# A change to a kernel

A Trainium2 kernel in raw Bass. Each change is traced through the code before it is run; then its result is given, and at the end why.

## The inputs

From the reference program:

~~~python
kernel_name = 'mk_conv_preact_d2_conv_nchw512_r4_e65bf3'
~~~

The reference program's inputs, by name, type and shape:

~~~text
x: float32 [32, 128, 56, 56]
L0_conv_w_offset: float32 [3, 1, 3]
L0_conv_w_deform: float32 [1, 1, 3]
L0_conv_b_deform: float32 [1]
L1_conv_k1_w: float32 [64, 128]
L1_conv_k1_b: float32 [64]
L1_conv_k1_g: float32 [64]
L1_conv_k1_be: float32 [64]
L1_conv_k1_m: float32 [64]
L1_conv_k1_v: float32 [64]
L1_conv_k2_w: float32 [64, 64]
L1_conv_k2_b: float32 [64]
L1_conv_k2_g: float32 [64]
L1_conv_k2_be: float32 [64]
L1_conv_k2_m: float32 [64]
L1_conv_k2_v: float32 [64]
L1_conv_q1_w: float32 [64, 128]
L1_conv_q1_b: float32 [64]
L1_conv_q1_g: float32 [64]
L1_conv_q1_be: float32 [64]
L1_conv_q1_m: float32 [64]
L1_conv_q1_v: float32 [64]
L1_conv_q2_w: float32 [64, 64]
L1_conv_q2_b: float32 [64]
L1_conv_q2_g: float32 [64]
L1_conv_q2_be: float32 [64]
L1_conv_q2_m: float32 [64]
L1_conv_q2_v: float32 [64]
L1_conv_v_w: float32 [64, 128]
L1_conv_v_b: float32 [64]
L1_conv_w_w: float32 [128, 64]
L1_conv_w_b: float32 [128]
~~~

## The kernel

This version passes the check below. Parts that the changes do not touch are left out, as marked.

~~~python
from contextlib import ExitStack
import concourse.bass as bass
from concourse import mybir
F32 = mybir.dt.float32
F32R = mybir.dt.float32r
I32 = mybir.dt.int32
ALU = mybir.AluOpType
ACT = mybir.ActivationFunctionType
P = 128
NIMG = 32
ROUND = 4
ROUNDS = (NIMG - 4) // ROUND
H = W = 56
HALO = 4
HD = 64
GN = 4
EPS = 1e-5
NEG = -1e30
LN3 = 1.0986122886681098
TAPS = 3
UNITS = 7
STRIPS = 7
SIDE = 8
UPIX = SIDE * SIDE
SPIX = UNITS * UPIX
CHUNKS = 8
BLOCKS = 8
PROWS = H + 2 * HALO
BPIX = PROWS * SIDE
PAIRS = 4
KEYS = 4 * UPIX
TILES = 25
BATCH = 448
RAWPIX = PROWS * W
RAWS = 4
RING = 5
EPAIRS = (TILES + 1) // 2
ESTRIPS = 4
BTYPES = 5
SCALE, TRANSPOSE, CONTEXT, FINAL = 1, 3, 5, 6
G_SLOT = [-11, -6, -4, 1, 3, 7, 10]
V_SLOT = [-8, -7, -4, -1, 3, 6, 10, 13]
STATS = {-11: (0, 1), 0: (2, 3), 7: (4, 5), 8: (6,)}
LOAD = 10
CH = dict(aggr=10, c1=11, d1=12, c2=14, d3=15, p3=15, c3=19, d4=20, a4=21, p4=21, d6=24,
          a6=24, d7=25, p7=25, c4=26, d9=27, p9=28, c5=29, d11=30, p11=30, pw=32, c6=33, d13=34,
          pb=36)
CHAIN_READS = ((2, "d1"), (4, "d3"), (7, "d4"), (11, "d9"), (13, "d11"), (16, "d13"))
N_DG, N_PG, N_CG, N_AG = 16, 33 + 4 + 9, 6, 4
def half_tile(h):
    return divmod(h, UNITS)
def last_tile(s):
    return (UNITS * s + UNITS - 1) // 2
def special(t):
    return t < TILES - 1 and half_tile(2 * t)[0] != half_tile(2 * t + 1)[0]
class Image:
    def __init__(self, offset, register=None):
        self.offset, self.register = offset, register
    def __add__(self, n):
        return Image(self.offset + n, self.register)
    def exists(self):
        return self.register is not None or 0 <= self.offset < NIMG
    def parity(self):
        return self.offset % 2
    def index(self):
        return self.offset if self.register is None else self.register * ROUND + self.offset
class Event:
    def __init__(self, sem, per, step=1):
        self.sem, self.per, self.step = sem, per, step
        self.before, self.here = 0, 0
    def next(self, n=1):
        self.here += n
        return self.sem
    def count(self, m, k):
        return max(0, m.offset // self.step * self.per + k - self.before)
    def end_part(self, rounds):
        self.before += self.here * rounds
        self.here = 0
def lagged(n, t, lag):
    return (n, t - lag) if t >= lag else (n + -1, t - lag + TILES)
def slots(first, last, drain=0, register=None):
    for o in range(first, last + 1):
        for t in range(TILES):
            yield Image(o, register), t
    for t in range(drain):
        yield Image(last + 1, register), t
def build(nc, x, par, w1, w2, wv, wo, bo, bv, wg, out):
    with ExitStack() as ctx:
        def sb(name, shape, dt=F32):
            return ctx.enter_context(nc.sbuf_tensor(name, shape, dt))
        def sem(name):
            return ctx.enter_context(nc.semaphore(name))
        ident = sb("ident", [P, P])
        ones = sb("ones", [P, P])
# ... lines 95 to 114 left out
        bn_t = sb("bn_t", [P, 2])
# ... lines 116 to 127 left out
        wvoT = sb("wvoT", [P, P])
# ... lines 129 to 133 left out
        wvox = sb("wvox", [P, 2, P])
        b1x = sb("b1x", [P, 2])
        yb_row = sb("yb_row", [P, P])
        xb_diag = sb("xb_diag", [P, P])
# ... lines 138 to 140 left out
        bias = sb("bias", [P, 2, 3, BTYPES, P])
        hid = sb("hid", [P, SPIX])
        qq = sb("qq", [P, TILES, P])
        kk = sb("kk", [P, BLOCKS, BPIX])
# ... lines 145 to 159 left out
        ps_s = [ctx.enter_context(nc.psum_tensor(f"ps_s{i}", [P, 512], F32)) for i in range(2)]
        ps_t = [ctx.enter_context(nc.psum_tensor(f"ps_t{i}", [P, 512], F32)) for i in range(2)]
        ps_o = [ctx.enter_context(nc.psum_tensor(f"ps_o{i}", [P, 512], F32)) for i in range(2)]
        ps_p = ctx.enter_context(nc.psum_tensor("ps_p", [P, 512], F32))
        ps_v = ctx.enter_context(nc.psum_tensor("ps_v", [P, 512], F32))
        def strip_of(m, s):
            return raw[:, m.offset % RAWS, HALO * W:(HALO + H) * W].rearrange(
                "p (r c) -> p r c", c=W)[:, :, SIDE * s:SIDE * (s + 1)]
# ... lines 168 to 172 left out
        a_zero = sem("a_zero")
# ... lines 174 to 179 left out
        N_ID = 2
        N_IOTA = N_ID + 1 + 4
        N_BAND = N_IOTA + 3 + 4
        events = []
        def event(name, per, step=1):
            events.append(Event(sem(name), per, step))
            return events[-1]
        x_in = [event("x_in0", 16, 2), event("x_in1", 16, 2)]
        stored = [event("stored0", 16, 2), event("stored1", 16, 2)]
        s_done = event("s_done", TILES)
# ... lines 190 to 199 left out
        qk_ps = event("qk_ps", STRIPS)
        q_done = event("q_done", STRIPS)
        k_done = event("k_done", STRIPS)
        k_copied = [event("k_copied0", 16 * 10), event("k_copied1", 16 * 3)]
        v_ps = event("v_ps", 2 * PAIRS)
# ... lines 205 to 207 left out
        bs_done = event("bs_done", UNITS)
        dg, pg, cg, ag = event("dg", N_DG), event("pg", N_PG), event("cg", N_CG), event("ag", N_AG)
        K_COPIES = [1, 1, 3, 1, 3, 1, 3]
        def copies(g):
            return 16 * sum(K_COPIES[i] for i in range(g % 2, g + 1, 2))
        def items_at(n, t):
            for m, rel in ((n, t), (n + 1, t - TILES)):
                if m.exists():
                    yield m, rel
        def chain_at(n, t):
            for m, rel in ((n + 3, t - TILES), (n + 2, t), (n + 1, t + TILES)):
                if m.exists():
                    yield m, rel
        D, SQ, VE, R, T0, PL, POS, ZS, EX, GATE, RG, M1, AV, D1, SQ1, VE1, R1, BM, M1G = (
            0, 1, 2, 3, 4, 5, 6, 9, 10, 11, 12, 13, 14, 15, 16, 17, 18, 19, 20)
        X_A, X_B, Y_A, Y_B = 24, 28, 32, 36
        def col(c, n=1):
            return g1[:, c:c + n]
        def images(first, last, drain=0, register=None):
            with nc.Block() as block:
                @block.sync
                def _(sp):
                    sp.dma_start(par_s[:], par.rearrange("p (a b) -> p a b", a=2)).then_inc(in_par, 16)
                    sp.dma_start(wg_s[:], wg.partition_broadcast(P)).then_inc(in_par, 16)
                    def weights():
                        sp.wait_ge(v_zero, 1)
                        for s, d in ((w1_s[:], w1), (w2_s[0:HD, 0:HD], w2[0:HD, :]), (w2_s[HD:P, HD:P], w2[HD:P, :]),
                                     (wv_s[:], wv), (wo_s[:], wo), (bo_s[:], bo), (bv_s[:], bv)):
                            sp.dma_start(s, d).then_inc(in_w, 16)
                    def load(m):
                        sp.wait_ge(stored[m.parity()].sem, stored[m.parity()].count(m + -4, 16))
                        sp.wait_ge(x_in[m.parity()].sem, x_in[m.parity()].count(m + -2, 16))
                        sp.dma_start(raw[:, m.offset % RAWS, HALO * W:(HALO + H) * W],
                                     x[m.index(), :, :]).then_inc(x_in[m.parity()].next(16), 16)
                    def store(m):
                        sp.wait_ge(o_done.sem, o_done.count(m, STRIPS))
                        sp.dma_start(out[m.index(), :, :],
                                     raw[:, m.offset % RAWS, HALO * W:(HALO + H) * W]
                                     ).then_inc(stored[m.parity()].next(16), 16)
                    def keys(m, g):
                        copied = k_copied[g % 2]
                        sp.wait_ge(k_done.sem, k_done.count(m, g + 1))
                        sp.wait_ge(copied.sem, copied.count(m, copies(g - 2) if g >= 2 else 0))
                        blocks = slice(g, g + 1 if g < STRIPS - 1 else g + 2)
                        sp.dma_start(kk[HD:P, blocks, 0:BPIX - UPIX],
                                     kk[0:HD, blocks, UPIX:BPIX]).then_inc(copied.next(16), 16)
                        if g >= 2 and g % 2 == 0:
                            s = g - 2
                            sp.dma_start(ksp[0:HD, s // 2, :, :],
                                         kk[0:HD, s:s + 2, BPIX - 2 * UPIX:BPIX]).then_inc(copied.next(16), 16)
                            sp.dma_start(ksp[HD:P, s // 2, :, :],
                                         kk[0:HD, s + 1:s + 3, 0:2 * UPIX]).then_inc(copied.next(16), 16)
                    def values(m, s):
                        sp.wait_ge(v_done.sem, v_done.count(m, s + 3))
                        sp.wait_ge(v_copied.sem, v_copied.count(m, 32 * (s // 2)))
                        sp.dma_start(v[0:HD, s, :, :], v[HD:P, s - 1, :, :]).then_inc(v_copied.next(16), 16)
                        sp.dma_start(v[HD:P, s, :, :], v[0:HD, s + 1, :, :]).then_inc(v_copied.next(16), 16)
                    def slot(n, t):
                        if t == LOAD and (n + 3).exists():
                            load(n + 3)
                            if n.offset == first:
                                weights()
                        m, k = lagged(n, t, FINAL)
                        if k == TILES - 1 and m.exists():
                            store(m)
                        for m, rel in items_at(n, t):
                            for g, at in enumerate(G_SLOT):
                                if rel == at + 2:
                                    keys(m, g)
                            for s in (1, 3, 5):
                                if rel == V_SLOT[s + 2] + 1:
                                    values(m, s)
# ... lines 280 to 284 left out
                def _(pe):
                    def scores(n, t):
# ... lines 287 to 300 left out
                        nc.tensor.matmul(ps_s[i][:, 0:KEYS].rearrange("p (s h k) -> p h s k", s=2, h=2), qq[:, t, :],
                                         window.rearrange("p h (s k) -> p h s k", s=2),
                                         start=True, stop=True).then_inc(s_done.next(), 1)
                    def transposed(n, t):
                        j = t // 2
                        o = ps_t[(EPAIRS * n.parity() + j) % 2]
                        pe.wait_ge(n_done.sem, n_done.count(n, t + 1))
                        if t % 2 == 0:
                            pe.wait_ge(eT_done.sem, eT_done.count(n, j - 1))
                        base = KEYS * (t % 2)
                        for i in range(2):
                            last = nc.tensor.transpose(
                                o[:, base:base + KEYS].rearrange("p (a s k) -> p s a k", a=2, s=2)[:, i],
                                e[:, t % RING, P * i:P * (i + 1)], ident[:])
                        last.then_inc(t_done.next(), 1)
                    def context(n, t):
                        pe.wait_ge(eT_done.sem, eT_done.count(n, t // 2 + 1))
                        for h in (2 * t, 2 * t + 1):
                            s, u = half_tile(h)
                            if s == STRIPS:
                                continue
                            if u == 0:
                                pe.wait_ge(o_done.sem, o_done.count(n, s - 1))
                                if s % 2 == 0:
                                    pe.wait_ge(v_done.sem, v_done.count(n, s + 2))
                                else:
                                    pe.wait_ge(v_copied.sem, v_copied.count(n, 32 * (s // 2 + 1)))
                            o = ps_o[(STRIPS * n.parity() + s) % 2]
                            for c in ([u] if u < UNITS - 1 else [u, u + 1]):
                                a, b = max(0, 2 * c - 1), min(2 * UNITS, 2 * c + 1)
                                base = 2 * UNITS * (s % ESTRIPS)
                                last = nc.tensor.matmul(
                                    o[:, UPIX * max(0, c - 1):UPIX * min(UNITS, c + 1)], v[:, s, c, :],
                                    eT[:, UPIX * (base + a):UPIX * (base + b)], start=(c == 0),
                                    stop=(c == CHUNKS - 1), skip_group_check=True)
                        last.then_inc(c_done.next(), 1)
                    def hidden(m, g):
                        if g == 0:
                            pe.wait_ge(dg.sem, dg.count(m, 14))
                            pe.wait_ge(pg.sem, pg.count(m, 37))
                        pe.wait_ge(q_done.sem, q_done.count(m, g))
                        pe.wait_ge(k_done.sem, k_done.count(m, g))
                        nc.tensor.matmul(ps_p[:, 0:SPIX].rearrange("p (r c) -> p r c", c=SIDE), w1x[:, m.parity(), :],
                                         strip_of(m, g), start=True, stop=True).then_inc(h_ps.next(), 1)
                    def query_and_key(m, g):
                        pe.wait_ge(h_done.sem, h_done.count(m, g + 1))
                        nc.tensor.matmul(ps_p[:, 0:SPIX], w2T[:], hid[:], start=True,
                                         stop=True).then_inc(qk_ps.next(), 1)
                    def values(m, b):
                        i = b // 2
                        pe.wait_ge(v_done.sem, v_done.count(m, b))
                        pe.wait_ge(xb_done.sem, xb_done.count(m, 2 * i + 2))
                        held = [k for k, at in CHAIN_READS if CH[at] < V_SLOT[b]]
                        if held and (m + 2).exists():
                            pe.wait_ge(dg.sem, dg.count(m + 2, max(held)))
                        if (m + 1).exists():
                            held = [k for k, at in CHAIN_READS if CH[at] < V_SLOT[b] + TILES]
                            pe.wait_ge(dg.sem, dg.count(m + 1, max(held, default=0)))
                        held = [k for k, at in CHAIN_READS if CH[at] < V_SLOT[b] + 2 * TILES]
                        pe.wait_ge(dg.sem, dg.count(m, max(held)))
                        for j in range(4):
                            last = nc.tensor.matmul(ps_v[:, P * j:P * (j + 1)], xb[:, i, 4 * (b % 2) + j, :, :].rearrange("p h k -> p (h k)"),
                                                    wvox[:, m.parity(), :], start=True, stop=True)
                        last.then_inc(v_ps.next(), 1)
                    def chain(m, at):
                        if at in (CH["c1"], CH["c2"], CH["c3"], CH["c4"], CH["c5"], CH["c6"]):
                            banks = sum(v_at <= at - TILES for v_at in V_SLOT)
                            if banks:
                                pe.wait_ge(v_done.sem, v_done.count(m + -1, banks))
                            else:
                                banks = sum(v_at <= at for v_at in V_SLOT)
                                pe.wait_ge(v_done.sem, v_done.count(m + -2, banks))
                        def avg(k, src, ready, to):
                            pe.wait_ge(dg.sem, dg.count(m, ready))
                            nc.tensor.matmul(ps_v[:, to:to + 1], group_avg[:], src, start=True,
                                             stop=True).then_inc(cg.next(), 1)
                        if at == CH["c1"]:
                            pe.wait_ge(g_const, N_BAND)
                            avg(1, st[:, 0:1], 1, 0)
                        if at == CH["c2"]:
                            avg(2, col(SQ), 3, 1)
                        if at == CH["c3"]:
                            pe.wait_ge(pg.sem, pg.count(m, 7))
                            for k in range(TAPS):
                                nc.tensor.matmul(ps_v[:, 4 + k:5 + k], conv[:, k, :], col(PL), start=True, stop=True)
                            nc.tensor.matmul(ps_v[:, 8:8 + P], ones[:], diag[:], start=True, stop=True).then_inc(cg.next(), 1)
                        if at == CH["c4"]:
                            pe.wait_ge(pg.sem, pg.count(m, 20))
                            nc.tensor.matmul(ps_v[:, 2:3], group_avg[:], col(M1), start=True, stop=True).then_inc(cg.next(), 1)
                        if at == CH["c5"]:
                            avg(5, col(SQ1), 12, 3)
                        if at == CH["c6"]:
                            pe.wait_ge(pg.sem, pg.count(m, 37))
                            nc.tensor.matmul(ps_v[:, 0:1], w1T[:], col(Y_B + m.parity()), start=True, stop=True)
                            nc.tensor.matmul(ps_v[:, P:2 * P], yb_row[:], wvoT[:], start=True, stop=True)
                            nc.tensor.matmul(ps_v[:, 2 * P:3 * P], ones[:], xb_diag[:], start=True,
                                             stop=True).then_inc(cg.next(), 1)
                    def tables(t):
                        if t == CH["c2"] + 1:
                            pe.wait_ge(g_const, N_ID)
                            pe.wait_ge(v_w, 3)
                            nc.tensor.transpose(ps_p[:, 0:P], w1_s[:], ident[:])
                            nc.tensor.transpose(ps_p[:, P:2 * P], w2_s[:], ident[:])
                            nc.tensor.transpose(ps_p[:, 2 * P:3 * P], wo_s[:], ident[:]).then_inc(t_w, 1)
                        if t == CH["c3"] - 1:
                            pe.wait_ge(v_tab, 3)
                            pe.wait_ge(dg.sem, dg.count(Image(0), 4))
                            nc.tensor.matmul(ps_v[:, 0:P], wv_s[0:HD, :], woT[0:HD, :], start=True, stop=True)
                            nc.tensor.matmul(ps_v[:, P:2 * P], bv_row[0:HD, :], woT[0:HD, :], start=True,
                                             stop=True).then_inc(t_vo, 1)
                        if t == CH["c3"]:
                            pe.wait_ge(v_w, 12)
                            pe.wait_ge(v_tab, 5)
                    def slot(n, t):
                        if n.offset == first + 1:
                            tables(t)
                        if n.exists():
                            scores(n, t)
                        m, k = lagged(n, t, TRANSPOSE)
                        if m.exists():
                            transposed(m, k)
                        for m, rel in items_at(n, t):
                            for g, at in enumerate(G_SLOT):
                                if rel == at:
                                    hidden(m, g)
                                if rel == at + 1:
                                    query_and_key(m, g)
                            if rel in V_SLOT:
                                values(m, V_SLOT.index(rel))
                        m, k = lagged(n, t, CONTEXT)
                        if m.exists():
                            context(m, k)
                        for m, at in chain_at(n, t):
                            chain(m, at)
                    for n, t in slots(first, last, drain, register):
                        slot(n, t)
                @block.scalar
                def _(act):
                    act.wait_ge(v_zero, 2)
                    for to in (qq[:].rearrange("p a b -> p (a b)"), kk[:].rearrange("p a b -> p (a b)"),
                               xb[:].rearrange("p a b c d -> p (a b c d)")):
                        nc.scalar.activation(to, zero[:].to_broadcast([P, to.shape[1]]),
                                             ACT.Copy).then_inc(a_zero, 1)
                    act.wait_ge(g_zs, 1)
                    act.wait_ge(a_zero, 1)
                    def exponentials(n, t):
                        i = t % RING
                        act.wait_ge(z_done.sem, z_done.count(n, t + 1))
                        act.wait_ge(rz_done.sem, rz_done.count(n, t + 1 - RING))
                        nc.scalar.activation(e[:, i, :], e[:, i, :], ACT.Exp, bias=zmin[:, i:i + 1], scale=-1.0,
                                             accum_out=zs[:, i:i + 1]).then_inc(e_done.next(), 1)
                    def copy(n, j):
                        last = min(2 * j + 1, TILES - 1)
                        act.wait_ge(t_done.sem, t_done.count(n, last + 1))
                        h = 4 * j
                        s = half_tile(h)[0]
                        if s >= ESTRIPS:
                            act.wait_ge(c_done.sem, c_done.count(n, 2 * j + 2 - ESTRIPS * UNITS // 2))
                        else:
                            act.wait_ge(c_done.sem, c_done.count(n + -1, min(TILES, 2 * j + 2 + ESTRIPS * UNITS // 2)))
                        base = 2 * UPIX * (h % (ESTRIPS * UNITS))
                        size = 4 * 2 * UPIX if last == 2 * j + 1 else 2 * UPIX
                        nc.scalar.activation(eT[:, base:base + size], ps_t[(EPAIRS * n.parity() + j) % 2][:, 0:size],
                                             ACT.Copy).then_inc(eT_done.next(), 1)
                    def queries(m, g):
                        act.wait_ge(qk_ps.sem, qk_ps.count(m, g + 1))
                        act.wait_ge(s_done.sem, s_done.count(m + -1, last_tile(g) + 1))
                        src = ps_p[0:HD, 0:SPIX].rearrange("p (u k) -> p u k", k=UPIX)
                        first = UNITS * g // 2
                        for b in range(2):
                            units = range((b + g) % 2, UNITS, 2)
                            at = (UNITS * g + units[0]) // 2
                            last = nc.scalar.activation(
                                qq[HD * b:HD * (b + 1), at:at + len(units), UPIX * b:UPIX * (b + 1)],
                                src[:, units[0]:UNITS:2, :], ACT.Relu, bias=bn_t[0:HD, 1:2])
                        last.then_inc(q_done.next(), 1)
                    def slot(n, t):
                        if n.exists():
                            exponentials(n, t)
                        m, k = lagged(n, t, TRANSPOSE)
                        if m.exists() and (k % 2 == 1 or k == TILES - 1):
                            copy(m, k // 2)
                        for m, rel in items_at(n, t):
                            for g, at in enumerate(G_SLOT):
                                if rel == at:
                                    act.wait_ge(h_ps.sem, h_ps.count(m, g + 1))
                                    act.wait_ge(qk_ps.sem, qk_ps.count(m, g))
                                    nc.scalar.activation(hid[:], ps_p[:, 0:SPIX], ACT.Relu,
                                                         bias=b1x[:, m.parity():m.parity() + 1]).then_inc(h_done.next(), 1)
                                if rel == at + 1:
                                    queries(m, g)
                        for m, at in chain_at(n, t):
                            if at == CH["a4"]:
                                act.wait_ge(dg.sem, dg.count(m, 6))
                                act.wait_ge(pg.sem, pg.count((m + -1), 13))
                                for k in range(TAPS):
                                    nc.scalar.activation(hats[:, k, 0, :], iota_f[:], ACT.Abs, bias=col(POS + k),
                                                         scale=-1.0).then_inc(ag.next(), 1)
                            if at == CH["a6"]:
                                act.wait_ge(dg.sem, dg.count(m, 8))
                                nc.scalar.activation(col(EX), col(ZS), ACT.Exp, bias=nbd[:, 0:1],
                                                     scale=-1.0).then_inc(ag.next(), 1)
                    for n, t in slots(first, last, drain, register):
                        slot(n, t)
                @block.gpsimd
                def _(gp):
                    n = [0]
                    def done(instruction):
                        n[0] += 1
                        instruction.then_inc(g_const, 1)
                        gp.wait_ge(g_const, n[0])
# ... lines 512 to 532 left out
                    def bn(instruction):
                        k[0] += 1
                        instruction.then_inc(g_bn, 1)
                        gp.wait_ge(g_bn, k[0])
# ... lines 537 to 548 left out
                    gp.memset(zs[:], 1.0).then_inc(g_zs, 1)
                    gp.wait_ge(a_zero, 3)
                    def chain(m, at):
                        def steps(first, *instructions):
                            for i, make in enumerate(instructions):
                                gp.wait_ge(pg.sem, pg.count(m, first + i))
                                make().then_inc(pg.next(), 1)
                        def rsqrt(to, ve, t):
                            return (lambda: gp.tensor_tensor(to, ve, mhalf[:, 0:1], ALU.pow),
                                    lambda: gp.tensor_tensor(t, to, to, ALU.mult),
                                    lambda: gp.tensor_tensor(t, t, ve, ALU.mult),
                                    lambda: gp.tensor_scalar(t, t, -0.5, 1.5, ALU.mult, ALU.add),
                                    lambda: gp.tensor_tensor(to, to, t, ALU.mult))
# ... lines 562 to 568 left out
                            def tap(k):
                                far, hat = hats[:, k, 0, :], hats[:, k, 1, :]
                                return (lambda: gp.tensor_scalar(hat, far, -1.0, 1.0, ALU.mult, ALU.add),
                                        lambda: gp.tensor_scalar(hat, hat, 0.0, wg_s[:, 9 + k:10 + k], ALU.max, ALU.mult))
# ... lines 573 to 575 left out
                        if at == CH["p7"]:
                            gp.wait_ge(dg.sem, dg.count(m, 10))
                            gp.wait_ge(o_done.sem, o_done.count(m + -4, STRIPS))
                            a = col(X_A + m.offset % RAWS)
                            steps(15,
# ... lines 581 to 588 left out
                        if at == CH["p9"]:
                            gp.wait_ge(dg.sem, dg.count(m, 11))
                            steps(23,
                                  lambda: gp.tensor_tensor(col(BM), col(D1), col(M1), ALU.subtract),
                                  lambda: gp.tensor_tensor(col(BM), col(BM), col(M1G), ALU.subtract),
                                  lambda: gp.tensor_tensor(col(X_B + m.parity()), bo_s[:], col(M1G), ALU.subtract))
                        if at == CH["p11"]:
                            gp.wait_ge(dg.sem, dg.count(m, 13))
                            steps(26, *rsqrt(col(R1), col(VE1), col(T0)),
                                  lambda: gp.tensor_tensor(col(Y_A + m.parity()), col(X_A + m.offset % RAWS), col(R1),
                                                           ALU.mult),
                                  lambda: gp.tensor_tensor(col(Y_B + m.parity()), col(BM), col(R1), ALU.mult))
                        if at == CH["pw"]:
                            i = m.parity()
                            gp.wait_ge(h_ps.sem, h_ps.count(m + -2, STRIPS))
                            gp.wait_ge(v_ps.sem, v_ps.count(m + -2, 2 * PAIRS))
                            gp.wait_ge(cg.sem, cg.count(m + -1, 6))
                            steps(33,
                                  lambda: gp.tensor_scalar(w1x[:, i, :], w1T[:], col(Y_A + i), None, ALU.mult),
                                  lambda: gp.tensor_scalar(wvox[:, i, :], wvoT[:], col(Y_A + i), None, ALU.mult),
                                  lambda: gp.tensor_scalar(yb_row[:], ones[:], col(Y_B + i), None, ALU.mult),
                                  lambda: gp.tensor_scalar(xb_diag[:], ident[:], col(X_B + i), None, ALU.mult))
                        if at in range(CH["pb"], CH["pb"] + 3):
                            i, c = m.parity(), at - CH["pb"]
                            if c == 0:
                                gp.wait_ge(dg.sem, dg.count(m, 16))
                                gp.wait_ge(v_done.sem, v_done.count(m + -2, 2 * PAIRS))
                            wide = [P, 3, P]
                            steps(37 + 3 * c,
                                  lambda: gp.tensor_tensor(btmp[:], d_row[:].unsqueeze(1).to_broadcast(wide),
                                                           inside[:, c, :].unsqueeze(2).to_broadcast(wide), ALU.mult),
                                  lambda: gp.tensor_tensor(bias[:, i, c, 0:BTYPES:BTYPES - 1, :], btmp[:, 0:3:2, :],
                                                           r_row[:].unsqueeze(1).to_broadcast([P, 2, P]), ALU.add),
                                  lambda: gp.tensor_tensor(bias[:, i, c, 1:4, :], btmp[:, 1:2, :].to_broadcast(wide),
                                                           r_row[:].unsqueeze(1).to_broadcast(wide), ALU.add))
                    def spread(m, b):
                        i, half = divmod(b, 2)
                        if b == 0:
                            gp.wait_ge(x_in[m.parity()].sem, x_in[m.parity()].count(m, 16))
                        gp.wait_ge(v_ps.sem, v_ps.count(m + -1, 2 * i + 2))
                        first = HALO if b == 0 else 0
                        last = HALO if b == BLOCKS - 1 else SIDE
                        src = raw[:, m.offset % RAWS, :].rearrange("p (n r c) -> p n r c", r=SIDE, c=W)
                        at = SIDE * b - HALO
                        gp.tensor_copy(
                            xb[:, i, :, half, :].rearrange("p n (r c) -> p n r c", c=SIDE)[:, :, :, first:last],
                            src[:, :, :, at + first:at + last]).then_inc(xb_done.next(), 1)
                    def slot(n, t):
                        for m, at in chain_at(n, t):
                            chain(m, at)
                        for m, rel in items_at(n, t):
                            for b in range(BLOCKS):
                                if rel == V_SLOT[b // 2 * 2] - 4 + b % 2:
                                    spread(m, b)
                    for n, t in slots(first, last, drain, register):
                        slot(n, t)
                @block.vector
                def _(dve):
                    nc.vector.memset(w2_s[:], 0.0).then_inc(v_zero, 1)
                    nc.vector.memset(zero[:], 0.0).then_inc(v_zero, 1)
                    nc.vector.memset(raw[:, :, 0:HALO * W], 0.0)
                    nc.vector.memset(raw[:, :, (HALO + H) * W:], 0.0).then_inc(v_zero, 1)
                    nc.vector.memset(inside[:], 1.0).then_inc(v_edge, 1)
                    dve.wait_ge(g_const, N_ID)
                    dve.wait_ge(v_edge, 1)
                    flat = junk[:].rearrange("p (h r c) -> p h r c", h=2, r=SIDE)
                    eye = ident[:].rearrange("p (h r c) -> p h r c", h=2, r=SIDE)
                    n = 1
                    for k, (hs, rs, cs) in enumerate(((slice(0, 1), slice(0, SIDE), slice(0, HALO)),
                                                      (slice(1, 2), slice(0, SIDE), slice(HALO, SIDE)),
                                                      (slice(0, 2), slice(0, HALO), slice(0, SIDE)),
                                                      (slice(0, 2), slice(HALO, SIDE), slice(0, SIDE)))):
# ... lines 661 to 681 left out
                    def made(instruction):
                        steps[0] += 1
                        instruction.then_inc(v_mask, 1)
                        dve.wait_ge(v_mask, steps[0])
# ... lines 686 to 706 left out
                    def cross(k, a, op):
                        for i in range(2):
                            rows = a[:, 0, SIDE * i:SIDE * (i + 1)].unsqueeze(1).unsqueeze(3).to_broadcast(outer)
                            columns = a[:, 1, :].rearrange("p (h c) -> p h c", h=2).unsqueeze(2).to_broadcast(outer)
                            to = cells[:, k, P * i:P * (i + 1)].rearrange("p (h r c) -> p h r c", h=2, r=SIDE)
                            nc.vector.tensor_tensor(to, rows, columns, op).then_inc(v_mask, 1)
                            steps[0] += 1
                    cross(0, within, ALU.mult)
# ... lines 715 to 723 left out
                    def tables(t):
                        if t == CH["d1"] + 1:
                            dve.wait_ge(g_bn, 12)
                            dve.wait_ge(in_w, 7 * 16)
                            nc.vector.tensor_scalar(w1_s[:], w1_s[:], bn_s[:, 0:1], None, ALU.mult).then_inc(v_w, 1)
                            nc.vector.tensor_scalar(w2_s[:], w2_s[:], bn_s[:, 1:2], None, ALU.mult).then_inc(v_w, 1)
                            nc.vector.tensor_scalar(bv_row[:], ones[:], bv_s[:, 0:1], None, ALU.mult).then_inc(v_w, 1)
                        if t == CH["d3"] + 1:
                            dve.wait_ge(g_const, N_BAND)
# ... lines 733 to 735 left out
                            for j in (1, 2):
                                dve.wait_ge(v_w, 3 + 3 * j)
                                for k in range(TAPS):
                                    nc.vector.scalar_tensor_tensor(conv[:, k, :], band[:, j, :],
                                                                   wg_s[:, 3 * k + j:3 * k + j + 1], conv[:, k, :],
                                                                   ALU.mult, ALU.add).then_inc(v_w, 1)
                            dve.wait_ge(t_w, 1)
                            nc.vector.tensor_copy(w1T[:], ps_p[:, 0:P]).then_inc(v_tab, 1)
                            nc.vector.tensor_copy(w2T[:], ps_p[:, P:2 * P]).then_inc(v_tab, 1)
                            nc.vector.tensor_copy(woT[:], ps_p[:, 2 * P:3 * P]).then_inc(v_tab, 1)
                        if t == CH["d3"] + 2:
                            dve.wait_ge(t_vo, 1)
                            nc.vector.tensor_copy(wvoT[:], ps_v[:, 0:P]).then_inc(v_tab, 1)
                            nc.vector.tensor_copy(wobv[:], ps_v[:, P:2 * P]).then_inc(v_tab, 1)
                            dve.wait_ge(v_tab, 5)
                    def masked(n, t):
                        i = t % RING
                        dve.wait_ge(s_done.sem, s_done.count(n, t + 1))
                        dve.wait_ge(t_done.sem, t_done.count(n, t + 1 - RING))
                        dve.wait_ge(e_done.sem, e_done.count(n, t + 1 - RING))
                        nc.vector.tensor_tensor_reduce(
                            e[:, i, :], ps_s[(TILES * n.parity() + t) % 2][:, 0:KEYS],
                            mask[:].rearrange("p s h a b -> p (s h a b)"), scale=-1.0, scalar=3e38,
                            op0=ALU.add, op1=ALU.min, accum_out=zmin[:, i:i + 1]).then_inc(z_done.next(), 1)
                    def reciprocals(n, t):
                        i = t % RING
                        dve.wait_ge(e_done.sem, e_done.count(n, t + 1))
                        nc.vector.reciprocal(rz[:, i:i + 1], zs[:, i:i + 1]).then_inc(rz_done.next(), 1)
                    def scaled(n, t):
                        i = t % RING
                        dve.wait_ge(rz_done.sem, rz_done.count(n, t + 1))
                        nc.vector.tensor_scalar(e[:, i, :], e[:, i, :], rz[:, i:i + 1], None,
                                                ALU.mult).then_inc(n_done.next(), 1)
                    def final(n, s):
                        dve.wait_ge(c_done.sem, c_done.count(n, last_tile(s) + 1))
                        to = strip_of(n, s)
                        nc.vector.scalar_tensor_tensor(
                            to, to, col(X_A + n.offset % RAWS),
                            ps_o[(STRIPS * n.parity() + s) % 2][:, 0:SPIX].rearrange("p (r c) -> p r c", c=SIDE),
                            ALU.mult, ALU.add).then_inc(o_done.next(), 1)
                    def keys(m, g):
                        dve.wait_ge(a_zero, 3)
                        dve.wait_ge(qk_ps.sem, qk_ps.count(m, g + 1))
                        dve.wait_ge(s_done.sem, s_done.count(m + -1, last_tile(min(g + 1, STRIPS - 1)) + 1))
                        a = kk[0:HD, g, HALO * SIDE + HALO:HALO * SIDE + HALO + 1]
                        to = bass.AP(a.tensor, a.offset, [list(a.ap[0]), [BPIX - HALO, 2], [SIDE, H], [1, HALO]])
                        src = ps_p[HD:P, 0:SPIX].rearrange("p (r h c) -> p h r c", h=2, c=HALO)
                        nc.vector.tensor_scalar(to, src, bn_t[HD:P, 1:2], 0.0, ALU.add,
                                                ALU.max).then_inc(k_done.next(), 1)
                    def values(m, b):
                        i = b // 2
                        dve.wait_ge(v_ps.sem, v_ps.count(m, b + 1))
                        if b % 2 == 0:
                            dve.wait_ge(c_done.sem, c_done.count(m + -1, last_tile(min(2 * i + 1, STRIPS - 1)) + 1))
                        if b == 0:
                            dve.wait_ge(pg.sem, pg.count(m, N_PG))
                        side = 0 if i == 0 else 2 if i == PAIRS - 1 else 1
                        nc.vector.tensor_tensor(v[:, 2 * i, 4 * (b % 2):4 * (b % 2) + 4, :],
                                                ps_v[:].rearrange("p (a b) -> p a b", b=P),
                                                bias[:, m.parity(), side, b % 2:b % 2 + 4, :],
                                                ALU.add).then_inc(v_done.next(), 1)
                    def chain(m, at):
                        def step(k, instruction):
                            instruction.then_inc(dg.next(), 1)
                            dve.wait_ge(dg.sem, dg.count(m, k))
                        for u in STATS.get(at, ()):
                            if u == 0:
                                dve.wait_ge(x_in[m.parity()].sem, x_in[m.parity()].count(m, 16))
                                dve.wait_ge(dg.sem, dg.count(m + -1, 1))
                            first = HALO * W + BATCH * u
                            nc.vector.bn_stats(stats[:, u, :], raw[:, m.offset % RAWS, first:first + BATCH]
                                               ).then_inc(bs_done.next(), 1)
                        if at == CH["aggr"]:
                            dve.wait_ge(bs_done.sem, bs_done.count(m, UNITS))
                            dve.wait_ge(dg.sem, dg.count(m, 0))
                            step(1, nc.vector.bn_aggr(st[:], stats[:].rearrange("p a b -> p (a b)")))
                        if at == CH["d1"]:
                            dve.wait_ge(cg.sem, cg.count(m, 1))
                            step(2, nc.vector.tensor_tensor(col(D), st[:, 0:1], ps_v[:, 0:1], ALU.subtract))
                            step(3, nc.vector.scalar_tensor_tensor(col(SQ), col(D), col(D), st[:, 1:2],
                                                                   ALU.mult, ALU.add))
                        if at == CH["d3"]:
                            dve.wait_ge(cg.sem, cg.count(m, 2))
                            step(4, nc.vector.tensor_scalar(col(VE), ps_v[:, 1:2], EPS, None, ALU.add))
                        if at == CH["d4"]:
                            dve.wait_ge(cg.sem, cg.count(m, 3))
                            step(5, nc.vector.tensor_tensor(col(POS, 3), ps_v[:, 4:7], base_f[:], ALU.add))
                            step(6, nc.vector.tensor_scalar(col(POS, 3), col(POS, 3), 0.0, P - 1.0, ALU.max, ALU.min))
                            step(7, nc.vector.tensor_copy(pooled_row[:], ps_v[:, 8:8 + P]))
                        if at == CH["d6"]:
                            dve.wait_ge(pg.sem, pg.count(m, 15))
                            step(8, nc.vector.scalar_tensor_tensor(junk[:], pooled_row[:], 1.0, hat_sum[:],
                                                                   ALU.mult, ALU.mult, accum_out=col(ZS)))
                        if at == CH["d7"]:
                            dve.wait_ge(ag.sem, ag.count(m, 4))
                            step(9, nc.vector.tensor_scalar(col(EX), col(EX), 1.0, None, ALU.add))
                            step(10, nc.vector.reciprocal(col(GATE), col(EX)))
                        if at == CH["d9"]:
                            dve.wait_ge(cg.sem, cg.count(m, 4))
                            step(11, nc.vector.tensor_tensor(col(D1), col(M1), ps_v[:, 2:3], ALU.subtract))
                            dve.wait_ge(pg.sem, pg.count(m, 23))
                            step(12, nc.vector.scalar_tensor_tensor(col(SQ1), col(D1), col(D1), col(AV),
                                                                    ALU.mult, ALU.add))
                        if at == CH["d11"]:
                            dve.wait_ge(cg.sem, cg.count(m, 5))
                            step(13, nc.vector.tensor_scalar(col(VE1), ps_v[:, 3:4], EPS, None, ALU.add))
                        if at == CH["d13"]:
                            dve.wait_ge(cg.sem, cg.count(m, 6))
                            dve.wait_ge(h_done.sem, h_done.count(m + -2, STRIPS))
                            dve.wait_ge(pg.sem, pg.count(m + -1, N_PG))
                            step(14, nc.vector.tensor_tensor(b1x[:, m.parity():m.parity() + 1], ps_v[:, 0:1],
                                                             bn_t[:, 0:1], ALU.add))
                            step(15, nc.vector.tensor_tensor(d_row[:], ps_v[:, P:2 * P], wobv[:], ALU.add))
                            step(16, nc.vector.tensor_copy(r_row[:], ps_v[:, 2 * P:3 * P]))
                    def slot(n, t):
                        if n.offset == first + 1:
                            tables(t)
                        m, k = lagged(n, t, SCALE)
                        if m.exists():
                            reciprocals(m, k)
                        if n.exists():
                            masked(n, t)
                        if m.exists():
                            scaled(m, k)
                        for m, at in chain_at(n, t):
                            chain(m, at)
                        m, k = lagged(n, t, FINAL)
                        if m.exists():
                            for s in range(STRIPS):
                                if k == last_tile(s):
                                    final(m, s)
                        for m, rel in items_at(n, t):
                            for g, at in enumerate(G_SLOT):
                                if rel == at + 1:
                                    keys(m, g)
                            if rel in V_SLOT:
                                values(m, V_SLOT.index(rel))
                    for n, t in slots(first, last, drain, register):
                        slot(n, t)
        images(-3, NIMG - 1, drain=FINAL + 1)
def kernel(**inputs):
    import numpy as _np
    import concourse.bacc as _bacc
    from concourse import mybir as _mybir
# ... lines 880 to 882 left out
    def stacked(top, bottom, layer):
        return _np.stack([_np.concatenate([a[f"{top}{layer}_{p}"], a[f"{bottom}{layer}_{p}"]])
                          for p in ("b", "g", "be", "m", "v")], axis=1)
# ... lines 886 to 898 left out
    args = [nc.dram_tensor(k, t.shape, _mybir.dt.from_np(t.dtype), kind="ExternalInput").ap()
            for k, t in arrays.items()]
    args.append(nc.dram_tensor("out_0_dram", (NIMG, P, H * W), _mybir.dt.float32, kind="ExternalOutput").ap())
# ... lines 902 to 905 left out
~~~

## The check

Each version is built for the chip and then run in the instruction-level simulator with its race detector on. The run must end, and the outputs must be finite and agree with the reference within bounds. A version can fail by a data race, a semaphore race, a deadlock, NaN or inf, wrong values, a read of memory that it has not written, or a refusal by the build. The simulator fills memory that was never written with NaN and refuses most reads of bytes that still belong to an earlier tile. The race detector takes semaphore waits and drains, with what follows from them, as order. Queue order serves between TensorE's matmuls and transposes, except in the row-tile case below; on another engine it does not order a compute instruction's write after an earlier compute instruction's read, whatever the distance. It also counts as data races, when nothing orders them, two engines on one PSUM bank and 32-partition quadrant, reads included; two matmuls from different row tiles of one tiling mode into one bank and quadrant; and two Pool instructions in which different Q7 cores both read or both write the same 16 partitions, the cores being counted from each operand's start partition. A wait on an engine's compute instruction covers its earlier compute instructions. Most reads of SBUF or PSUM bytes last written under another tensor's name are refused, padding included.

## Change 1, to the kernel above

~~~diff
--- before.py
+++ after.py
@@ -38,12 +38,12 @@
 ESTRIPS = 4
 BTYPES = 5
 SCALE, TRANSPOSE, CONTEXT, FINAL = 1, 3, 5, 6
-G_SLOT = [-11, -6, -4, 1, 3, 7, 10]
-V_SLOT = [-8, -7, -4, -1, 3, 6, 10, 13]
-STATS = {-11: (0, 1), 0: (2, 3), 7: (4, 5), 8: (6,)}
-LOAD = 10
+G_SLOT = [-10, -6, -3, 1, 4, 8, 11]
+V_SLOT = [-8, -7, -4, -1, 4, 7, 10, 13]
+STATS = {-5: (0,), -3: (1,), 0: (2,), 2: (3,), 3: (4,), 6: (5,), 8: (6,)}
+LOAD = 15
 CH = dict(aggr=10, c1=11, d1=12, c2=14, d3=15, p3=15, c3=19, d4=20, a4=21, p4=21, d6=24,
-          a6=24, d7=25, p7=25, c4=26, d9=27, p9=28, c5=29, d11=30, p11=30, pw=32, c6=33, d13=34,
+          a6=24, d7=25, p7=25, c4=27, d9=28, p9=28, c5=30, d11=31, p11=31, pw=33, c6=34, d13=35,
           pb=36)
 CHAIN_READS = ((2, "d1"), (4, "d3"), (7, "d4"), (11, "d9"), (13, "d11"), (16, "d13"))
 N_DG, N_PG, N_CG, N_AG = 16, 33 + 4 + 9, 6, 4
@@ -215,7 +215,7 @@
                 if m.exists():
                     yield m, rel
         def chain_at(n, t):
-            for m, rel in ((n + 3, t - TILES), (n + 2, t), (n + 1, t + TILES)):
+            for m, rel in ((n + 1, t + TILES), (n + 2, t), (n + 3, t - TILES)):
                 if m.exists():
                     yield m, rel
         D, SQ, VE, R, T0, PL, POS, ZS, EX, GATE, RG, M1, AV, D1, SQ1, VE1, R1, BM, M1G = (
@@ -350,13 +350,13 @@
                         i = b // 2
                         pe.wait_ge(v_done.sem, v_done.count(m, b))
                         pe.wait_ge(xb_done.sem, xb_done.count(m, 2 * i + 2))
-                        held = [k for k, at in CHAIN_READS if CH[at] < V_SLOT[b]]
+                        held = [k for k, at in CHAIN_READS if CH[at] <= V_SLOT[b]]
                         if held and (m + 2).exists():
                             pe.wait_ge(dg.sem, dg.count(m + 2, max(held)))
                         if (m + 1).exists():
-                            held = [k for k, at in CHAIN_READS if CH[at] < V_SLOT[b] + TILES]
+                            held = [k for k, at in CHAIN_READS if CH[at] <= V_SLOT[b] + TILES]
                             pe.wait_ge(dg.sem, dg.count(m + 1, max(held, default=0)))
-                        held = [k for k, at in CHAIN_READS if CH[at] < V_SLOT[b] + 2 * TILES]
+                        held = [k for k, at in CHAIN_READS if CH[at] <= V_SLOT[b] + 2 * TILES]
                         pe.wait_ge(dg.sem, dg.count(m, max(held)))
                         for j in range(4):
                             last = nc.tensor.matmul(ps_v[:, P * j:P * (j + 1)], xb[:, i, 4 * (b % 2) + j, :, :].rearrange("p h k -> p (h k)"),
@@ -390,7 +390,7 @@
                         if at == CH["c5"]:
                             avg(5, col(SQ1), 12, 3)
                         if at == CH["c6"]:
-                            pe.wait_ge(pg.sem, pg.count(m, 37))
+                            pe.wait_ge(pg.sem, pg.count(m, 35))
                             nc.tensor.matmul(ps_v[:, 0:1], w1T[:], col(Y_B + m.parity()), start=True, stop=True)
                             nc.tensor.matmul(ps_v[:, P:2 * P], yb_row[:], wvoT[:], start=True, stop=True)
                             nc.tensor.matmul(ps_v[:, 2 * P:3 * P], ones[:], xb_diag[:], start=True,
@@ -423,13 +423,15 @@
                             for g, at in enumerate(G_SLOT):
                                 if rel == at:
                                     hidden(m, g)
-                                if rel == at + 1:
-                                    query_and_key(m, g)
                             if rel in V_SLOT:
                                 values(m, V_SLOT.index(rel))
                         m, k = lagged(n, t, CONTEXT)
                         if m.exists():
                             context(m, k)
+                        for m, rel in items_at(n, t):
+                            for g, at in enumerate(G_SLOT):
+                                if rel == at + 1:
+                                    query_and_key(m, g)
                         for m, at in chain_at(n, t):
                             chain(m, at)
                     for n, t in slots(first, last, drain, register):
@@ -442,7 +444,7 @@
                         nc.scalar.activation(to, zero[:].to_broadcast([P, to.shape[1]]),
                                              ACT.Copy).then_inc(a_zero, 1)
                     act.wait_ge(g_zs, 1)
-                    act.wait_ge(a_zero, 1)
+                    act.wait_ge(a_zero, 2)
                     def exponentials(n, t):
                         i = t % RING
                         act.wait_ge(z_done.sem, z_done.count(n, t + 1))
@@ -474,6 +476,13 @@
                                 qq[HD * b:HD * (b + 1), at:at + len(units), UPIX * b:UPIX * (b + 1)],
                                 src[:, units[0]:UNITS:2, :], ACT.Relu, bias=bn_t[0:HD, 1:2])
                         last.then_inc(q_done.next(), 1)
+                    def keys(m, g):
+                        act.wait_ge(qk_ps.sem, qk_ps.count(m, g + 1))
+                        act.wait_ge(s_done.sem, s_done.count(m + -1, last_tile(min(g + 1, STRIPS - 1)) + 1))
+                        a = kk[0:HD, g, HALO * SIDE + HALO:HALO * SIDE + HALO + 1]
+                        to = bass.AP(a.tensor, a.offset, [list(a.ap[0]), [BPIX - HALO, 2], [SIDE, H], [1, HALO]])
+                        src = ps_p[HD:P, 0:SPIX].rearrange("p (r h c) -> p h r c", h=2, c=HALO)
+                        nc.scalar.activation(to, src, ACT.Relu, bias=bn_t[HD:P, 1:2]).then_inc(k_done.next(), 1)
                     def slot(n, t):
                         if n.exists():
                             exponentials(n, t)
@@ -488,6 +497,7 @@
                                     nc.scalar.activation(hid[:], ps_p[:, 0:SPIX], ACT.Relu,
                                                          bias=b1x[:, m.parity():m.parity() + 1]).then_inc(h_done.next(), 1)
                                 if rel == at + 1:
+                                    keys(m, g)
                                     queries(m, g)
                         for m, at in chain_at(n, t):
                             if at == CH["a4"]:
@@ -604,10 +614,10 @@
                             gp.wait_ge(v_ps.sem, v_ps.count(m + -2, 2 * PAIRS))
                             gp.wait_ge(cg.sem, cg.count(m + -1, 6))
                             steps(33,
+                                  lambda: gp.tensor_scalar(yb_row[:], ones[:], col(Y_B + i), None, ALU.mult),
+                                  lambda: gp.tensor_scalar(xb_diag[:], ident[:], col(X_B + i), None, ALU.mult),
                                   lambda: gp.tensor_scalar(w1x[:, i, :], w1T[:], col(Y_A + i), None, ALU.mult),
-                                  lambda: gp.tensor_scalar(wvox[:, i, :], wvoT[:], col(Y_A + i), None, ALU.mult),
-                                  lambda: gp.tensor_scalar(yb_row[:], ones[:], col(Y_B + i), None, ALU.mult),
-                                  lambda: gp.tensor_scalar(xb_diag[:], ident[:], col(X_B + i), None, ALU.mult))
+                                  lambda: gp.tensor_scalar(wvox[:, i, :], wvoT[:], col(Y_A + i), None, ALU.mult))
                         if at in range(CH["pb"], CH["pb"] + 3):
                             i, c = m.parity(), at - CH["pb"]
                             if c == 0:
@@ -638,7 +648,7 @@
                             chain(m, at)
                         for m, rel in items_at(n, t):
                             for b in range(BLOCKS):
-                                if rel == V_SLOT[b // 2 * 2] - 4 + b % 2:
+                                if rel == V_SLOT[b // 2 * 2] - 6 + b % 2:
                                     spread(m, b)
                     for n, t in slots(first, last, drain, register):
                         slot(n, t)
@@ -773,15 +783,6 @@
                             to, to, col(X_A + n.offset % RAWS),
                             ps_o[(STRIPS * n.parity() + s) % 2][:, 0:SPIX].rearrange("p (r c) -> p r c", c=SIDE),
                             ALU.mult, ALU.add).then_inc(o_done.next(), 1)
-                    def keys(m, g):
-                        dve.wait_ge(a_zero, 3)
-                        dve.wait_ge(qk_ps.sem, qk_ps.count(m, g + 1))
-                        dve.wait_ge(s_done.sem, s_done.count(m + -1, last_tile(min(g + 1, STRIPS - 1)) + 1))
-                        a = kk[0:HD, g, HALO * SIDE + HALO:HALO * SIDE + HALO + 1]
-                        to = bass.AP(a.tensor, a.offset, [list(a.ap[0]), [BPIX - HALO, 2], [SIDE, H], [1, HALO]])
-                        src = ps_p[HD:P, 0:SPIX].rearrange("p (r h c) -> p h r c", h=2, c=HALO)
-                        nc.vector.tensor_scalar(to, src, bn_t[HD:P, 1:2], 0.0, ALU.add,
-                                                ALU.max).then_inc(k_done.next(), 1)
                     def values(m, b):
                         i = b // 2
                         dve.wait_ge(v_ps.sem, v_ps.count(m, b + 1))
@@ -865,9 +866,6 @@
                                 if k == last_tile(s):
                                     final(m, s)
                         for m, rel in items_at(n, t):
-                            for g, at in enumerate(G_SLOT):
-                                if rel == at + 1:
-                                    keys(m, g)
                             if rel in V_SLOT:
                                 values(m, V_SLOT.index(rel))
                     for n, t in slots(first, last, drain, register):
~~~

### Trace

**Step 1. The hunks.**
- Schedule constants: `G_SLOT`, `V_SLOT`, `STATS`, `LOAD`, and `c4, d9, c5, d11, p11, pw, c6, d13` move by a slot or a few.
- `chain_at`: the order inside one slot becomes n+1, n+2, n+3.
- PE `values`: `<` becomes `<=` for the `dg` waits that guard `ps_v`.
- PE `c6`: `pg` wait 37 becomes 35. Pool `pw`: `yb_row`, `xb_diag` go before `w1x`, `wvox`.
- PE `slot`: `query_and_key` goes after `context`.
- ACT: `a_zero` wait 1 becomes 2, and a new `keys` reads `ps_p[HD:P]`, writes `kk[0:HD]` and bumps `k_done`. DVE `keys` is removed with its waits on `a_zero`, `qk_ps` and `s_done`.
- Pool `spread`: two slots earlier (`- 6`), touching `xb`, `raw`, `xb_done`.

**Step 2. `dg` counting.** `count(m, k)` is 16m + k, so every step of m must precede step 1 of m+1. `d13=35` of m falls at (m-1, 10), since 10 + 25 = 35. `aggr=10` of m+1 falls at (m-1, 10) too. Does `aggr` come first? The new `chain_at` yields n+1 first, so steps 14 to 16 of m run, then step 1 of m+1, whose `dve.wait_ge(dg.sem, dg.count(m, 0))` agrees. For `cg`, c6 is at t=9 and c1 at 11. For `pg`, pb is at 11 to 13 and p3 at 15. The counts hold.

**Step 3. Statistics and loads.** `STATS` covers units 0 to 6 once each, unit 0 first. For m, unit 0 is at (m-3, 20), after `aggr` of m-1 at (m-3, 10), and it waits `dg.count(m + -1, 1)`. The last unit is at 8 and `aggr` waits all seven. The load of m is at (m-3, 15), before its first reader at 20. It waits `stored` of m-4, issued at (m-3, 5). First trip: image 0 loads at (-3, 15), with `weights()` behind it; DVE needs them at (-2, 13). Neither a cycle nor an early overwrite of `raw` appears.

**Step 4. `ps_v`, shared by values and chain.** Modulo 25, values sit at 17, 18, 21, 24, 4, 7, 10, 13. Pairs c/d sit at 11/12, 14/15, 19/20, 2/3, 5/6, 9/10. The only value slot inside a pair is 10: c6 writes at 9, d13 reads at 10, values b=6 writes at 10. Can PE overwrite before d13 reads? For b=6, 10 + 25 = 35, and `CH[at] <= V_SLOT[b] + TILES` includes d13, so PE waits `dg.count(m + 1, 16)`. Other slots: b=4 gives 29, waits 11; b=5 gives 32, waits 13; b=0 gives 17, waits 4; b=2 gives 21, waits 7; b=7 waits 2 of m+2 (d1=12 ≤ 13).
In the opposite direction, c1 at 11 waits `v_done.count(m + -2, 7)`, which includes b=6. c2 waits 8, c3 waits 2 of m-1, c4 waits 4, c5 waits 5, c6 waits 6. These match the values issued before, since chain follows values in PE's slot. DVE readers are thus ordered against PE writers, as the Trainium skill's PSUM page demands by bank and quadrant.

**Step 5. A cycle at slot 10?** PE values wait for DVE's d13. DVE runs masked, scaled, chain, then values. `masked` needs scores of slot 10, issued by PE before values. d13 needs `cg` 6 from PE slot 9, `h_done` of m-2 and `pg` of m-1, all earlier. Only afterwards does DVE wait on `v_ps`. No cycle.

**Step 6. `c6` and `pw`.** `steps(33, ...)` makes `yb_row` at count 34 and `xb_diag` at 35. c6 reads `w1T`, `Y_B` (count 33), `yb_row`, `wvoT`, `ones`, `xb_diag`. Thirty-five is enough. `w1x` and `wvox` come at 36 and 37; `hidden` at g=0 waits 37 at t=15 and values of that image start at 17 on the same queue. Pool overwrites `yb_row` only after `cg.count(m + -1, 6)`. This suspicion closes.

**Step 7. `keys` on ACT.** Input is partitions 64 to 127 of PSUM, bias `bn_t[HD:P, 1:2]` on the same partitions, output 0 to 63; `queries` with b=1 already shifts by 64 the other way. Three free dimensions fit the 4-D operand. max(x + b, 0) equals Relu with bias. ACT may read PSUM by the Trainium skill's PSUM page. `bn_t` is ordered by `g_bn` 12, `v_w`, PE, `qk_ps`. The zeroing of `kk` is the second `a_zero` increment, and `act.wait_ge(a_zero, 2)` orders it before `keys`. Pool still waits 3 for `xb`.
For the previous image's readers, `s_done` up to `last_tile(g + 1)` is kept. g=0 at t=16 needs tile 6; g=2 at t=23 needs tile 13. PE `hidden` waits `q_done` and `k_done` before overwriting `ps_p`. Both readers are now on one engine, so no cross-engine read pair remains there.

**Step 8. What DVE lost.** Does any DVE write need the removed waits? `v` waits on `v_ps` and `c_done`, `e` on `t_done` and `e_done`, `raw` on `c_done`, `b1x` on `h_done`. None touches `kk`, `qq` or `ps_p`, except the startup tables that read `ps_p`, and `hidden` of image 0 waits `dg` 14, later in DVE's queue. SP reads `kk` behind `k_done`, now signalled by ACT after its zeroing.

**Step 9. `query_and_key` after `context`.** Hidden slots modulo 25 are 15, 19, 22, 1, 4, 8, 11; the second matmul is one later: 16, 20, 23, 2, 5, 9, 12. No slot holds both. Context of tile 2j sits at 2j+5 and its copy at 2j+4 (tile 24's at 27); of PE's work, ACT's slot 2j+4 needs only that through the same slot. Context at strip 1 (slot 8) needs SP's copy at 0; strip 3 (15) at 8; strip 5 (22) at 14. No cycle.

**Step 10. Keys against scores.** Parts of `scores` are left out. SP key copies land at -8, -4, -1, 3, 6, 10, 13. Strip 2 begins at tile 7 and wants block 3 (slot 3); special tile 10 wants g=4 (slot 6); tile 17 wants g=6 (slot 13). Progress holds for these needs.

**Step 11. `spread`.** Slots are -14, -13, -10, -9, -2, -1, 4, 5, in block order. It waits `v_ps.count(m + -1, 2 * i + 2)`: i=0 at t=11 needs two banks long done, i=3 at rel 4 needs all eight, done at rel 13 of m-1. Values wait `xb_done` 2, 4, 6, 8 at -8, -4, 4, 10. DVE's in-place `final` of strip 0 is at slot 9, behind context, which needed the values at -8 and -4. For image 0, `x_in` was met long before.

**Step 12. Weighing.** No fault was found. The riskiest access is the values matmul of b=6 into `ps_v` beside d13's read in the same slot; it is closed by `CH[at] <= V_SLOT[b] + TILES`. The new same-slot d13/aggr meeting is closed by the reordered `chain_at`. The forecast is a pass, with leftover risk in the omitted lines of `scores` and the chain.

Verdict before the run: it passes the check (chance of passing: 88 in 100).

### Result

The version passed the check. It also gave the right result on a Trainium2 chip.

## Why change 1 passed

A near version deadlocked:

~~~text
DeadlockException: Deadlock detected!
simulate(): machine quiescent with 10 timeline(s) still parked — deadlock:
  Core 0: DVE waits for an instruction of its own.
  Core 0: DVE is stuck at I-24019 (BNStatsAggregate, kernel.py:812): dg (Sem138) is 13 and must be >= 16. DVE I-24019 (BNStatsAggregate, kernel.py:812) would add 1, but DVE is stuck at it; 498 more instructions would add to it.
  Core 0: ACT is stuck at I-13848 (EventSemaphore, just before kernel.py:497): h_ps (Sem126) is 0 and must be >= 1. PE I-1525 (Matmult, kernel.py:343) would add 1, but comes 5 instructions after I-1517, where PE is stuck; 223 more instructions would add to it.
[cut]
~~~

From that version to this one:

~~~diff
--- before.py
+++ after.py
@@ -216,5 +216,5 @@
                     yield m, rel
         def chain_at(n, t):
-            for m, rel in ((n + 3, t - TILES), (n + 2, t), (n + 1, t + TILES)):
+            for m, rel in ((n + 1, t + TILES), (n + 2, t), (n + 3, t - TILES)):
                 if m.exists():
                     yield m, rel
~~~

The place most easily broken is the slot where two images meet on DVE. `d13=35` puts the last three `dg` steps (14 to 16) of image m at slot (m-1, 10). `aggr=10` of image m+1 falls in the same slot. `aggr` waits `dg.count(m, 0)` with its own m, which is 16 for image 1, and the last increments towards that value are the d13 steps of image 0.

DVE takes its queue in order, so a wait on increments that stand later in that queue never ends. This follows from the code, and the message says the same. The passing version yields `(n + 1, t + TILES)` first, so d13 runs before `aggr`.

The near version yields n+3, n+2, n+1. Its DVE stops at `BNStatsAggregate` with `dg` at 13, needing 16: steps 1 to 13 of image 0 are done, and 14 to 16 are queued behind the stuck instruction. 13 done, 1 stuck and 498 later make 512, which is 32 images of 16 steps. ACT's stop on `h_ps` is likely a consequence: the message has PE stuck ahead of `hidden`, and by the code c1 of image 1, at (-1, 11) before `hidden` at (-1, 15), waits `dg` 17, while `hidden` itself waits `dg` 14; the rest of the message is cut.

Before the change `d13=34` fell at slot 9, ahead of `aggr`, so the old order was harmless there. The passing version also gave the right result on a chip.

The trace in hindsight. The forecast was right. Step 2 decided it: d13 of m and `aggr` of m+1 both fall at (m-1, 10), and the reordered `chain_at` runs steps 14 to 16 first. Recounted and agreeing: `ps_v` slots and the b=6 wait for 16 (35 ≤ 35), `pg` 35 for `c6`, tiles 6 and 13 for `keys`, spread slots -14 to 5. Step 10 rests on left-out lines of `scores`; the pass settles in the simulator its doubt about progress, as well as whether ACT `keys` is accepted with its shifted output.

To carry over. When schedule constants move, list the steps of neighbouring images that now share a slot on one engine, and check that the loop issues the increments before the wait that needs them on that same in-order queue.
